# A change to a kernel

A Trainium2 kernel in Tile. Each change is traced through the code before it is run; then its result is given, and at the end why.

## The inputs

From the reference program:

~~~python
kernel_name = 'mk_adj_resnorm_d2_adj_512_c99611'
def setup_inputs(seed: int = 0):
    np.random.seed(seed)
    _w = jnp.asarray
    def _rec_inputs():
        import jax
        import jax.numpy as jnp
        _gk = jax.random.key(seed)
        x = -0.0002928 + 1 * jax.random.normal(jax.random.fold_in(_gk, 1), (128, 128, 512), jnp.float32)
        _a = jax.random.bernoulli(jax.random.fold_in(_gk, 2), 0.125, (128, 128, 128))
        adj = _a
        return x, adj
    x, adj = _rec_inputs()
    def _L0_gnn_setup():
        import jax, jax.numpy as jnp
        import numpy as np
        QUERY_DIM = 512
        HEADS = 4
        DIM_HEAD = 64
        INNER = HEADS * DIM_HEAD
        B, N = (4, 2048)
        key = jax.random.key(seed)
        ks = jax.random.split(key, 6)
        s = 1.0 / np.sqrt(QUERY_DIM)
        x = jax.random.normal(ks[0], (B, N, QUERY_DIM), dtype=jnp.float32)
        adjacency_mask = jax.random.randint(ks[1], (B, N, N), 0, 2) > 0
        Wq = jax.random.normal(ks[2], (QUERY_DIM, INNER), dtype=jnp.float32) * s
        Wk = jax.random.normal(ks[3], (QUERY_DIM, INNER), dtype=jnp.float32) * s
        Wv = jax.random.normal(ks[4], (QUERY_DIM, INNER), dtype=jnp.float32) * s
        Wo = jax.random.normal(ks[5], (INNER, QUERY_DIM), dtype=jnp.float32) * (1.0 / np.sqrt(INNER))
        bo = jnp.zeros((QUERY_DIM,), dtype=jnp.float32)
        return {'x': x, 'adjacency_mask': adjacency_mask, 'Wq': Wq, 'Wk': Wk, 'Wv': Wv, 'Wo': Wo, 'bo': bo}
    _L0_gnn_all = _L0_gnn_setup()
    _L0_gnn_in = {k: v for k, v in _L0_gnn_all.items() if k in ('Wq', 'Wk', 'Wv', 'Wo', 'bo', )}
    del _L0_gnn_all
    def _L1_gnn_setup():
        import jax, jax.numpy as jnp
        import numpy as np
        EMB = 512
        HEADS = 8
        HEAD_DIM = 64
        INNER = HEADS * HEAD_DIM
        B, S = (2, 2048)
        SCALE = HEAD_DIM ** (-0.5)
        MIN_SCORE = -1000000000.0
        LN_EPS = 1e-05
        key = jax.random.key(seed)
        ks = jax.random.split(key, 6)
        x = jax.random.normal(ks[0], (B, S, EMB), dtype=jnp.float32)
        graph_mask = jax.random.uniform(ks[1], (B, S, S)) < 0.05
        gamma = jnp.ones((EMB,), jnp.float32)
        beta = jnp.zeros((EMB,), jnp.float32)
        w_qkv = jax.random.normal(ks[2], (3 * INNER, EMB), jnp.float32) * EMB ** (-0.5)
        w_out = jax.random.normal(ks[3], (EMB, INNER), jnp.float32) * INNER ** (-0.5)
        b_out = jnp.zeros((EMB,), jnp.float32)
        return {'x': x, 'graph_mask': graph_mask, 'gamma': gamma, 'beta': beta, 'w_qkv': w_qkv, 'w_out': w_out, 'b_out': b_out}
    _L1_gnn_all = _L1_gnn_setup()
    _L1_gnn_in = {k: v for k, v in _L1_gnn_all.items() if k in ('gamma', 'beta', 'w_qkv', 'w_out', 'b_out', )}
    del _L1_gnn_all
    return {
        "x": x,
        "adj": adj,
        "L0_gnn_Wq": _L0_gnn_in["Wq"],
        "L0_gnn_Wk": _L0_gnn_in["Wk"],
        "L0_gnn_Wv": _L0_gnn_in["Wv"],
        "L0_gnn_Wo": _L0_gnn_in["Wo"],
        "L0_gnn_bo": _L0_gnn_in["bo"],
        "L1_gnn_gamma": _L1_gnn_in["gamma"],
        "L1_gnn_beta": _L1_gnn_in["beta"],
        "L1_gnn_w_qkv": _L1_gnn_in["w_qkv"],
        "L1_gnn_w_out": _L1_gnn_in["w_out"],
        "L1_gnn_b_out": _L1_gnn_in["b_out"],
    }
~~~

## The kernel

This version passes the check below.

~~~python
from contextlib import ExitStack
import numpy as np
import concourse.bass as bass
import concourse.tile as tile
from concourse import mybir
from concourse._compat import with_exitstack
from concourse.masks import make_identity
F32 = mybir.dt.float32
U8 = mybir.dt.uint8
AF = mybir.ActivationFunctionType
ALU = mybir.AluOpType
AX = mybir.AxisListType
PSUM = bass.MemoryType.PSUM
P = 128
D = 64
G = 2
EPS = 1e-5
NEG0 = -float(np.finfo(np.float32).max)
NEG1 = -1e9
SCALE = D ** -0.5
@with_exitstack
def kernel_body(ctx: ExitStack, tc: tile.TileContext, x, adj, wq, wk, wv, wo, bo,
                            gamma, beta, w_qkv, w_out, b_out, out):
    nc = tc.nc
    B, N, E = x.shape
    KC = E // P
    NG = B // G
    T = G * N
    INNER = (wq.shape[1], w_out.shape[1])
    HEADS = (INNER[0] // D, INNER[1] // D)
    const = ctx.enter_context(tc.tile_pool(name="const", bufs=1))
    one = ctx.enter_context(tc.tile_pool(name="one", bufs=1))
    two = ctx.enter_context(tc.tile_pool(name="two", bufs=2))
    three = ctx.enter_context(tc.tile_pool(name="three", bufs=3))
    six = ctx.enter_context(tc.tile_pool(name="six", bufs=6))
    dram = ctx.enter_context(tc.tile_pool(name="dram", bufs=2, space=bass.MemoryType.DRAM))
    ps_mm = ctx.enter_context(tc.tile_pool(name="ps_mm", bufs=4, space=PSUM))
    ps_st = ctx.enter_context(tc.tile_pool(name="ps_st", bufs=1, space=PSUM))
    ctx.enter_context(tc.manual_schedule())
    def mm_tile(name):
        return ps_mm.tile([P, 512], F32, tag="mm", name=name)
    later, latest = [], []
    def flush(what=later):
        while what:
            what.pop(0)()
    R, M = {}, {}
    spare = []
    def spare_rows(pool, tag, n):
        rows_n = pool.tile([P, n, E], F32, tag=tag, name=f"raw_{tag}_{len(spare)}")
        spare.extend(rows_n[:, i] for i in range(n))
    for i in range(4):
        spare_rows(six, "r", 2)
    for tag, n in (("qk1", 4), ("v1", 2), ("xT1", 2)):
        spare_rows(one, tag, n)
    def load(g):
        if g >= NG:
            return
        R[g] = six.tile([P, G, E], F32, tag="r", name=f"r_{g}")
        M[g] = six.tile([P, G, N], U8, tag="m", name=f"m_{g}")
        nc.sync.dma_start(R[g], x[g * G:(g + 1) * G].rearrange("b n e -> n b e"))
        nc.sync.dma_start(M[g], adj[g * G:(g + 1) * G].rearrange("b i j -> i b j"))
    R[0] = six.tile([P, G, E], F32, tag="r", name="r_0")
    M[0] = six.tile([P, G, N], U8, tag="m", name="m_0")
    for b in range(G):
        nc.sync.dma_start(R[0][:, b], x[b])
    ident = const.tile([P, P], F32, name="ident")
    make_identity(nc, ident)
    eye = const.tile([P, P], U8, name="eye")
    nc.vector.tensor_copy(eye, ident)
    mhalf = const.tile([P, 4], F32, name="mhalf")
    nc.gpsimd.memset(mhalf, -0.5)
    HF = INNER[0] // 2
    w0 = const.tile([P, KC, 2, 3, HF], F32, name="w0")
    ws0 = const.tile([P, 3, KC // 2, 3, HF], F32, name="ws0")
    for h in range(2):
        for i, w in enumerate((wq, wk, wv)):
            nc.sync.dma_start(w0[:, :, h, i, :], w[:, h * HF:(h + 1) * HF].rearrange("(c p) f -> p c f", p=P))
    nc.sync.dma_start(M[0], adj[:G].rearrange("b i j -> i b j"))
    load(1)
    wo0 = const.tile([P, INNER[0] // P, E], F32, name="wo0")
    nc.sync.dma_start(wo0, wo.rearrange("(c p) f -> p c f", p=P))
    bias0 = const.tile([P, E], F32, name="bias0")
    nc.sync.dma_start(bias0, bo[None, :].to_broadcast([P, E]))
    bias1 = const.tile([P, E], F32, name="bias1")
    w1 = const.tile([P, KC, 3 * INNER[1]], F32, name="w1")
    wo1 = const.tile([P, INNER[1] // P, E], F32, name="wo1")
    gb_raw = const.tile([2 * KC, P], F32, name="gb_raw")
    gb = const.tile([P, 2 * KC], F32, name="gb")
    setup = []
    def load_transposed(dst, src, name, scaled=0):
        rows, cols = src.shape
        raws = []
        for r in range(rows // P):
            raw = spare.pop(0)
            nc.sync.dma_start(raw, src[r * P:(r + 1) * P, :])
            raws.append(raw)
        def part(r):
            raw = raws[r]
            pt = mm_tile(f"{name}t_{r}")
            for c in range(cols // P):
                nc.tensor.transpose(pt[:, c * P:(c + 1) * P], raw[:, c * P:(c + 1) * P], ident)
            to = dst[:, :, r * P:(r + 1) * P]
            pt = pt.rearrange("p (c f) -> p c f", f=P)
            if r * P < scaled:
                nc.scalar.activation(to, pt, AF.Copy, scale=SCALE)
            elif r % 2:
                nc.scalar.copy(to, pt)
            else:
                nc.vector.tensor_copy(to, pt)
        setup.extend(lambda r=r: part(r) for r in range(rows // P))
    nc.sync.dma_start(gb_raw[:KC], gamma.rearrange("(c p) -> c p", p=P))
    nc.sync.dma_start(gb_raw[KC:], beta.rearrange("(c p) -> c p", p=P))
    def turn_gamma_beta():
        pt = mm_tile("gb_t")
        nc.tensor.transpose(pt[:, :2 * KC], gb_raw, ident[:2 * KC, :2 * KC])
        nc.vector.tensor_copy(gb, pt[:, :2 * KC])
    I1 = INNER[1]
    KH = KC // 2
    w1qk = w1[:, :, :2 * I1].rearrange("p c (t h f) -> p c t h f", t=2, h=2)
    w1v = w1[:, :, 2 * I1:].rearrange("p c (h f) -> p c h f", h=2)
    wsqk = const.tile([P, 3, KH, 2, I1 // 2], F32, name="wsqk")
    wsv = const.tile([P, 3, KH, I1 // 2], F32, name="wsv")
    def combine(eng, *sets):
        for n in range(4):
            for b11, b12, b21, b22, t2, t3, t4 in sets:
                o, a, b = ((b12, b12, b11), (t2, b22, b12), (t3, t2, b11), (t4, b21, t2))[n]
                eng.tensor_tensor(o, a, b, op=ALU.subtract)
    def weight_sums(w, ws):
        sets = []
        for c in range(KH):
            if w is w1qk:
                quarters = [w[:, d, :, h] for d in (c, KH + c) for h in range(2)]
            else:
                quarters = [w[:, d, h] for d in (c, KH + c) for h in range(2)]
            sets.append((*quarters, *(ws[:, i, c] for i in range(3))))
        combine(nc.vector, *sets)
    def weight_sums_0(eng, lo, hi):
        combine(eng, tuple(t.rearrange("p c t f -> p c (t f)") for t in (
            *(w0[:, c:c + KH, h, lo:hi] for c in (0, KH) for h in range(2)),
            *(ws0[:, i, :, lo:hi] for i in range(3)))))
    WSO = tuple(const.tile([P, 3, i // P // 2, E // 2], F32, name=f"wso{l}") for l, i in enumerate(INNER))
    def weight_sums_out(l):
        hk = INNER[l] // P // 2
        w = (wo0, wo1)[l]
        combine(nc.vector, (*(w[:, c:c + hk, h * E // 2:(h + 1) * E // 2] for c in (0, hk) for h in range(2)),
                            *(WSO[l][:, i] for i in range(3))))
    load_transposed(w1, w_qkv, "w_qkv", scaled=INNER[1])
    setup.append(turn_gamma_beta)
    load_transposed(wo1, w_out, "w_out")
    setup.append(setup.pop(-3))
    nc.sync.dma_start(bias1, b_out[None, :].to_broadcast([P, E]))
    WO = (wo0, wo1)
    RATIO, XT, QK, V, QKV = {}, {}, {}, {}, {}
    def put(t, name):
        scr = dram.tile(list(t.shape), F32, tag=name.split("_")[0], name=name)
        nc.sync.dma_start(scr, t)
        return scr
    def fetch(dst, scr):
        src = scr.rearrange("(a r) q x -> r q a x", r=32)
        for q in range(4):
            nc.sync.dma_start(dst[32 * q:32 * q + 32], src[:, q])
    SCR, RAW = {}, {}
    def turn(l, g):
        if not 0 <= g < NG:
            return
        t = one.tile([P, 4, G * KC * 32], F32, tag="turned", bufs=2, name=f"turned{l}_{g}")
        for b in range(G):
            nc.vector.transpose(t.rearrange("p a (b c i) -> p a b c i", b=G, c=KC)[:, :, b],
                                R[g][:, b].rearrange("p (c a i) -> p a c i", a=4, i=32))
        SCR[l] = put(t, f"scr{l}_{g}")
    def arrive(l, g):
        if not 0 <= g < NG:
            return
        RAW[l] = one.tile([P, 4, G, KC, 32], F32, tag="raw", name=f"raw{l}_{g}")
        fetch(RAW[l].rearrange("p a b c i -> p a (b c i)"), SCR[l])
    def transposed(g):
        xT = XT[0, g] = one.tile([P, KC, T], F32, tag="xT0", name=f"xT0_{g}")
        for b in range(G):
            pt = mm_tile(f"xt{g}_{b}")
            for c in range(KC):
                nc.tensor.transpose(pt[:, c * N:(c + 1) * N], R[g][:, b, c * P:(c + 1) * P], ident)
            (nc.scalar.copy, nc.vector.tensor_copy)[b](xT[:, :, b * N:(b + 1) * N],
                                                       pt.rearrange("p (c n) -> p c n", c=KC))
        if g > 0:
            sums(0, g)
    def in_order(g):
        if not 0 <= g < NG:
            return
        xT = XT[0, g] = one.tile([P, KC, T], F32, tag="xT0", name=f"xT0_{g}")
        for b in range(G):
            nc.scalar.copy(xT[:, :, b * N:(b + 1) * N].rearrange("p c (a j) -> p a c j", a=4),
                           RAW[0][:, :, b])
    def finish(g, half):
        if not 0 <= g < NG:
            return
        raw = RAW[1]
        if half == 0:
            XT[1, g] = one.tile([P, KC, T], F32, tag="xT1", name=f"xT1_{g}")
        xT = XT[1, g]
        for c in range(half * KH, (half + 1) * KH):
            nc.scalar.activation(xT[:, c, :].rearrange("p (b a j) -> p b a j", b=G, a=4),
                                 raw[:, :, :, c, :].rearrange("p a b j -> p b a j"),
                                 AF.Identity, bias=gb[:, KC + c:KC + c + 1], scale=gb[:, c:c + 1])
        if half == 1:
            sums(1, g)
    def finish_direct(g):
        xT = XT[1, g] = one.tile([P, KC, T], F32, tag="xT1", name=f"xT1_{g}")
        for b in range(G):
            pt = mm_tile(f"ht{g}_{b}")
            for c in range(KC):
                nc.tensor.transpose(pt[:, c * N:(c + 1) * N], R[g][:, b, c * P:(c + 1) * P], ident)
            for c in range(KC):
                o, i = xT[:, c, b * N:(b + 1) * N], pt[:, c * N:(c + 1) * N]
                scale, bias = gb[:, c:c + 1], gb[:, KC + c:KC + c + 1]
                if b == 0:
                    nc.scalar.activation(o, i, AF.Identity, bias=bias, scale=scale)
                else:
                    nc.vector.tensor_scalar(o, i, scale, bias, op0=ALU.mult, op1=ALU.add)
        sums(1, g)
    def sums(l, g):
        if not 0 <= g < NG:
            return
        xs = XS[l, g] = one.tile([P, 4, KH, N], F32, tag=f"xs{l}", name=f"xs{l}_{g}")
        halves_sums(xs, XT[l, g].rearrange("p (h c) (b n) -> p b h c n", h=2, b=2))
    def halves_sums(xs, a):
        s1, s2, s3, s4 = (xs[:, i] for i in range(4))
        for o, a0, a1, op in ((s1, a[:, 1, 0], a[:, 1, 1], ALU.add),
                              (s2, s1, a[:, 0, 0], ALU.subtract),
                              (s4, a[:, 0, 1], s2, ALU.subtract),
                              (s3, a[:, 0, 0], a[:, 1, 0], ALU.subtract)):
            nc.gpsimd.tensor_tensor(o, a0, a1, op=op)
    XS, ACC, EV = {}, {}, {}
    INTO = {1: ("a", True), 2: ("c", True), 6: ("a", False), 5: ("f", True), 7: ("a", False),
            4: ("a", False), 3: ("f", False)}
    def product(kind, g, i):
        if not 0 <= g < NG:
            return
        xT = XT[1, g].rearrange("p (h c) (b n) -> p b h c n", h=2, b=2)
        xs = XS[1, g]
        left = {1: xT[:, 0, 0], 2: xT[:, 0, 1], 3: xs[:, 3], 4: xT[:, 1, 1], 5: xs[:, 0],
                6: xs[:, 1], 7: xs[:, 2]}[i]
        w, ws = (w1qk, wsqk) if kind == "qk" else (w1v, wsv)
        def right(c):
            return {1: lambda: w[:, c, :, 0] if kind == "qk" else w[:, c, 0],
                    2: lambda: w[:, KH + c, :, 0] if kind == "qk" else w[:, KH + c, 0],
                    3: lambda: w[:, KH + c, :, 1] if kind == "qk" else w[:, KH + c, 1],
                    4: lambda: ws[:, 2, c], 5: lambda: w[:, c, :, 1] if kind == "qk" else w[:, c, 1],
                    6: lambda: ws[:, 0, c], 7: lambda: ws[:, 1, c]}[i]()
        which, first = INTO[i]
        if first and which == "c":
            ACC[kind, which] = mm_tile(f"{kind}{which}_{g}")
        elif first:
            ACC[kind, which] = ps_st.tile([P, 512], F32, tag=which, name=f"{kind}{which}_{g}")
        acc = ACC[kind, which]
        if kind == "qk":
            todo = [(acc[:, (t * 2 + j) * P:(t * 2 + j + 1) * P], right(c)[:, t, j * P:(j + 1) * P],
                     left[:, c], c) for t in range(2) for j in range(2) for c in range(KH)]
        else:
            todo = [(acc[:, :I1 // 2], left[:, c], right(c), c) for c in range(KH)]
        for n, (o, lhsT, rhs, c) in enumerate(todo):
            nc.tensor.matmul(o, lhsT, rhs, start=first and n == 0, stop=n == len(todo) - 1,
                             skip_group_check=True)
        taken(kind, g, i, acc)
    def taken(kind, g, i, acc):
        if i == 1:
            if kind == "qk":
                QK[1, g] = one.tile([P, 2 * I1 // P, T], F32, tag="qk1", name=f"qk1_{g}")
            else:
                V[1, g] = one.tile([P, G, I1], F32, tag="v1", name=f"v1_{g}")
        n = 512 if kind == "qk" else I1 // 2
        src = acc[:, :n]
        def whole(b, h):
            if kind == "qk":
                return QK[1, g].rearrange("p (t h j) n -> p t h j n", t=2, h=2)[:, :, h, :, b * N:(b + 1) * N]
            return V[1, g][:, b, h * n:(h + 1) * n]
        def like(ap, b, h):
            return ap.rearrange("p (t j n) -> p t j n", t=2, j=2) if kind == "qk" else ap
        if i in (1, 5, 6):
            e = one.tile([P, 512], F32, tag=f"e{i}", name=f"e{kind}{i}_{g}")[:, :n]
            EV[kind, i] = e
            nc.scalar.copy(e, src)
        elif i == 4:
            nc.scalar.copy(whole(1, 0), like(src, 1, 0))
        elif i in (2, 3, 7):
            b, h, e = {2: (0, 0, 1), 3: (0, 1, 6), 7: (1, 1, 5)}[i]
            nc.vector.tensor_add(whole(b, h), like(src, b, h), like(EV[kind, e], b, h))
    def product_0(g, *which):
        if not 0 <= g < NG:
            return
        xT = XT[0, g].rearrange("p (h c) (b n) -> p b h c n", h=2, b=2)
        xs = XS[0, g]
        for i in which:
            left = {1: xT[:, 0, 0], 2: xT[:, 0, 1], 3: xs[:, 3], 4: xT[:, 1, 1], 5: xs[:, 0],
                    6: xs[:, 1], 7: xs[:, 2]}[i]
            right = {1: w0[:, :KH, 0], 2: w0[:, KH:, 0], 3: w0[:, KH:, 1], 4: ws0[:, 2],
                     5: w0[:, :KH, 1], 6: ws0[:, 0], 7: ws0[:, 1]}[i]
            bank, first = INTO[i]
            if i == 1:
                QKV[g] = two.tile([P, G, 2, 3, P], F32, tag="qkv0", name=f"qkv0_{g}")
            if first and bank == "c":
                ACC[0, bank] = mm_tile(f"c0_{g}")
            elif first:
                ACC[0, bank] = ps_st.tile([P, 512], F32, tag=f"{bank}0", name=f"{bank}0_{g}")
            acc = ACC[0, bank]
            todo = [(t, c) for t in range(3) for c in range(KH)]
            for n, (t, c) in enumerate(todo):
                lhsT, rhs = (right[:, c, t], left[:, c]) if t < 2 else (left[:, c], right[:, c, t])
                nc.tensor.matmul(acc[:, t * P:(t + 1) * P], lhsT, rhs, start=first and n == 0,
                                 stop=n == len(todo) - 1, skip_group_check=True)
            src = acc[:, :3 * P]
            def whole(b, h):
                return QKV[g][:, b, h].rearrange("p t n -> p (t n)")
            if i in (1, 5, 6):
                EV[0, i] = one.tile([P, 512], F32, tag=f"e{i}", name=f"e0_{i}_{g}")[:, :3 * P]
                nc.scalar.copy(EV[0, i], src)
            elif i == 4:
                nc.scalar.copy(whole(1, 0), src)
            else:
                b, h, e = {2: (0, 0, 1), 3: (0, 1, 6), 7: (1, 1, 5)}[i]
                nc.vector.tensor_add(whole(b, h), src, EV[0, e])
    def plain_0(*what):
        xT = XT[0, 0]
        for kind, i in what:
            acc = mm_tile(f"plain_{kind}{i}")[:, :2 * P]
            for c in range(KC):
                lhsT, rhs = ((xT[:, c, i * N:(i + 1) * N], w0[:, c, :, 2]) if kind == 2 else
                             (w0[:, c, i, kind], xT[:, c]))
                nc.tensor.matmul(acc, lhsT, rhs, start=c == 0, stop=c == KC - 1)
            acc = acc.rearrange("p (x n) -> p x n", x=2)
            if kind == 0:
                nc.scalar.activation(QKV[0][:, :, i, 0], acc, AF.Copy, scale=SCALE)
            elif kind == 1:
                nc.vector.tensor_copy(QKV[0][:, :, i, 1], acc)
            else:
                nc.scalar.copy(QKV[0][:, i, :, 2], acc)
    def out_product(l, g, *which):
        if not 0 <= g < NG:
            return
        aT = AT[l, g]
        hk = INNER[l] // P // 2
        w, ws = WO[l], WSO[l]
        EH = E // 2
        for i in which:
            sums_at = {3: 3, 5: 0, 6: 1, 7: 2}
            left = (SO[l, g][:, sums_at[i]] if i in sums_at else
                    {1: aT[:, 0, :hk], 2: aT[:, 0, hk:], 4: aT[:, 1, hk:]}[i])
            right = {1: w[:, :hk, :EH], 2: w[:, hk:, :EH], 3: w[:, hk:, EH:], 4: ws[:, 2],
                     5: w[:, :hk, EH:], 6: ws[:, 0], 7: ws[:, 1]}[i]
            bank, first = INTO[i]
            if first and bank == "c":
                ACC["o", bank] = mm_tile(f"oc{l}_{g}")
            elif first:
                ACC["o", bank] = ps_st.tile([P, 512], F32, tag=(bank, f"{bank}0")[l == 1 or g >= NG - 2],
                                          name=f"o{bank}{l}_{g}")
            acc = ACC["o", bank][:, :EH]
            for c in range(hk):
                nc.tensor.matmul(acc, left[:, c], right[:, c], start=first and c == 0, stop=c == hk - 1,
                                 skip_group_check=True)
            b, h = {1: (0, 0), 2: (0, 0), 6: (0, 1), 3: (0, 1), 5: (1, 1), 7: (1, 1), 4: (1, 0)}[i]
            part = R[g][:, b, h * EH:(h + 1) * EH]
            nc.vector.tensor_add(part, acc, part)
    SM, TOTAL, NMAX, PT, AT, SO = {}, {}, {}, {}, {}, {}
    K0, K1 = HEADS[0] // 2, HEADS[1] // 2
    PARTS = (0, 1, 2)
    def group_of(s, part):
        g = s - (3 if part else 1)
        return g if 0 <= g < NG else None
    def scores(s):
        made = {}
        for part in PARTS:
            g = group_of(s, part)
            if g is None:
                continue
            if part == 1:
                ps = [ps_st.tile([P, 512], F32, tag=t, name=f"sc{part}_{g}_{t}") for t in ("a0", "f0")]
            else:
                ps = [mm_tile(f"sc{part}_{g}_{i}") for i in range(2)]
            ps = [x.rearrange("p (k n) -> p k n", n=N) for x in ps]
            if part == 0:
                for b in range(G):
                    for h in range(HEADS[0]):
                        r = slice((h % 2) * D, (h % 2 + 1) * D)
                        q_, k_ = (QKV[g][r, b, h // 2, i, :] for i in range(2))
                        nc.tensor.matmul(ps[h % 2][:, b * K0 + h // 2, :], q_, k_, start=True, stop=True)
            else:
                t = slice((part - 1) * N, part * N)
                for h in range(HEADS[1]):
                    r = slice((h % 2) * D, (h % 2 + 1) * D)
                    q_, k_ = (QK[1, g][r, i * K1 + h // 2, t] for i in range(2))
                    nc.tensor.matmul(ps[h % 2][:, h // 2, :], q_, k_, start=True, stop=True)
            made[part] = ps
        return made
    def with_self(g):
        if 0 <= g < NG:
            nc.vector.tensor_tensor(M[g], M[g], eye[:, None, :].to_broadcast([P, G, N]), op=ALU.max)
    def cleared(s, *parts):
        for part in parts:
            if group_of(s, part) is not None:
                sm = SM[part] = one.tile([P, 2, K1, N], F32, tag=f"sm{part}", name=f"sm{part}_{s}")
                nc.gpsimd.memset(sm, NEG1 if part else NEG0)
    def masked(made, s, *parts):
        for part in parts:
            g = group_of(s, part)
            if g is None:
                continue
            for i in range(2):
                if part == 0:
                    mask = M[g][:, :, None, :].to_broadcast([P, G, K0, N])
                    o, sc = (x.rearrange("p (b k) n -> p b k n", b=G) for x in (SM[0][:, i], made[0][i]))
                else:
                    mask = M[g][:, part - 1, None, :].to_broadcast([P, K1, N])
                    o, sc = SM[part][:, i], made[part][i]
                nc.vector.copy_predicated(o, mask, sc)
    def maxima(s, *parts):
        for part in parts:
            if group_of(s, part) is not None:
                NMAX[part] = one.tile([P, 2, K1], F32, tag=f"nmax{part}", name=f"nmax{part}_{s}")
                nc.vector.tensor_reduce(NMAX[part], SM[part], AX.X, ALU.max, negate=True)
                TOTAL[part] = one.tile([P, 2, K1], F32, tag=f"total{part}", name=f"total{part}_{s}")
    def exps(s, part, *halves):
        if group_of(s, part) is None:
            return
        sm, nmax, total = SM[part], NMAX[part], TOTAL[part]
        for i in halves:
            for k in range(K1):
                nc.scalar.activation(sm[:, i, k, :], sm[:, i, k, :], AF.Exp, bias=nmax[:, i, k:k + 1],
                                     accum_out=total[:, i, k:k + 1])
    def normalised(s, *parts):
        for part in parts:
            if group_of(s, part) is None:
                continue
            rec = one.tile([P, 2, K1], F32, tag=f"rec{part}", name=f"rec{part}_{s}")
            nc.vector.reciprocal(rec, TOTAL[part])
            nc.gpsimd.tensor_tensor(SM[part], SM[part], rec[:, :, :, None].to_broadcast([P, 2, K1, N]),
                                    op=ALU.mult)
    def turned_tile(s, part):
        pT = PT[group_of(s, part), part] = one.tile([P, 4, 2 * K1, 32], F32, tag=f"pT{part}",
                                                    name=f"pT{part}_{s}")
        return pT
    def blocks(s, *parts):
        for part in parts:
            if group_of(s, part) is not None:
                t = one.tile([P, 4, 2 * K1 * 32], F32, tag="turned", bufs=2, name=f"turnedp{part}_{s}")
                nc.vector.transpose(t.rearrange("p q (h r) -> p q h r", r=32),
                                    SM.pop(part).rearrange("p i k (q r) -> p q (i k) r", r=32))
                SCR["p", part] = put(t, f"scrp{part}_{s}")
    def probs_arrive(s, *parts):
        for part in parts:
            if group_of(s, part) is not None:
                fetch(turned_tile(s, part).rearrange("p a h i -> p a (h i)"), SCR.pop(("p", part)))
    def blocks_direct(s, *parts):
        for part in parts:
            if group_of(s, part) is None:
                continue
            sm, pT = SM.pop(part), turned_tile(s, part)
            for i in range(2):
                pt = mm_tile(f"pt{part}_{s}_{i}")
                for k in range(K1):
                    nc.tensor.transpose(pt[:, k * N:(k + 1) * N], sm[:, i, k, :], ident)
                (nc.scalar.copy, nc.vector.tensor_copy)[i](
                    pT[:, :, i * K1:(i + 1) * K1, :].rearrange("p a h r -> p h a r"),
                    pt.rearrange("p (h a r) -> p h a r", h=K1, a=4))
    def attend(s, *parts):
        for part in parts or PARTS:
            l = min(part, 1)
            g = s - (2, 4)[l]
            if not 0 <= g < NG:
                continue
            K = (K0, K1)[l]
            if part != 2:
                AT[l, g] = one.tile([P, G, K, N], F32, tag=f"aT{l}", name=f"aT{l}_{g}")
            pT = PT.pop((g, part))
            if part == 2:
                pm = mm_tile(f"av{part}_{g}")
            else:
                pm = ps_st.tile([P, 512], F32, tag="af"[part], name=f"av{part}_{g}")
            pm = pm.rearrange("p (k n) -> p k n", n=N)
            for b in range(G) if l == 0 else (part - 1,):
                for h in range(HEADS[l]):
                    i, kk = h % 2, h // 2
                    at = b * K0 + kk if l == 0 else kk
                    v = (QKV[g][:, b, kk, 2, i * D:(i + 1) * D] if l == 0
                         else V[1, g][:, b, h * D:(h + 1) * D])
                    nc.tensor.matmul(pm[i * D:(i + 1) * D, at, :].rearrange("p (a r) -> p a r", r=32), v,
                                     pT[:, :, i * K1 + at, :], start=True, stop=True)
            if l == 0:
                nc.scalar.copy(AT[l, g].rearrange("p b k n -> p (b k) n"), pm)
            else:
                nc.scalar.copy(AT[l, g][:, part - 1], pm)
    def out_sums(l, g):
        if not 0 <= g < NG:
            return
        K = HEADS[l] // 2
        so = SO[l, g] = one.tile([P, 4, K // 2, N], F32, tag=("so", "xs0")[l], name=f"so{l}_{g}")
        halves_sums(so, AT[l, g].rearrange("p b (h c) n -> p b h c n", h=2))
    def addend(l, g):
        if not 0 <= g < NG:
            return
        if l == 1:
            for b in range(G):
                nc.scalar.activation(R[g][:, b], R[g][:, b], AF.Copy, scale=RATIO[g][:, b:b + 1])
        nc.gpsimd.tensor_tensor(R[g], R[g], (bias0, bias1)[l][:, None, :].to_broadcast([P, G, E]),
                                op=ALU.add)
    MV = {}
    def stats(l, g, b):
        if not 0 <= g < NG:
            return
        if b == 0:
            MV[l, g] = two.tile([P, G, nc.vector.BN_AGGR_DIM], F32, tag="mv", name=f"mv{l}_{g}")
        st = three.tile([P, nc.vector.BN_STATS_DIM], F32, tag="st", name="st")
        nc.vector.bn_stats(st, R[g][:, b])
        nc.vector.bn_aggr(MV[l, g][:, b], st)
        if b == G - 1:
            roots(l, g)
    def power(l, g, var, n, plus, times=1.0):
        ve = two.tile([P, G], F32, tag=f"ve{n}", name=f"ve{l}{n}_{g}")
        nc.gpsimd.tensor_scalar(ve, var, times, plus, op0=ALU.mult, op1=ALU.add)
        root = two.tile([P, G], F32, tag=f"root{n}", name=f"root{l}{n}_{g}")
        nc.gpsimd.tensor_tensor(root, ve, mhalf[:, :G], op=ALU.pow)
        return ve, root
    def roots(l, g):
        mv = MV[l, g]
        if l == 0:
            ve1, root = power(l, g, mv[:, :, 1], 1, EPS * EPS, 1.0 + EPS)
        else:
            ve1, root = power(l, g, mv[:, :, 1], 1, EPS)
        shift = two.tile([P, G], F32, tag="shift", name=f"shift{l}_{g}")
        nc.gpsimd.tensor_tensor(shift, mv[:, :, 0], root, op=ALU.mult)
        nc.gpsimd.tensor_scalar_mul(shift, shift, -1.0)
        def ratios():
            ratio = RATIO[g] = three.tile([P, G], F32, tag="ratio", bufs=5, name=f"ratio_{g}")
            _, root0 = power(l, g, mv[:, :, 1], 0, EPS)
            nc.gpsimd.tensor_tensor(ratio, ve1, root, op=ALU.mult)
            nc.gpsimd.tensor_tensor(ratio, ratio, root0, op=ALU.mult)
        def norms():
            for b in range(G):
                nc.scalar.activation(R[g][:, b], R[g][:, b], AF.Identity, bias=shift[:, b:b + 1],
                                     scale=root[:, b:b + 1])
            if l == 1:
                nc.sync.dma_start(out[g * G:(g + 1) * G].rearrange("b n e -> n b e"), R[g])
        later.append(norms)
        if l == 0:
            latest.append(ratios)
    def whole_again():
        part = wo1[:, :K1 // 2, E // 2:]
        nc.vector.tensor_add(part, part, wo1[:, :K1 // 2, :E // 2])
    def out_plain(g, b, *steps):
        n = E // 2
        if 0 in steps:
            ACC["op", b] = ps_st.tile([P, 512], F32, tag=("a0", "f0")[b], name=f"op_{b}")
        acc = ACC["op", b]
        for i in steps:
            h = slice(i * n, (i + 1) * n)
            for c in range(K1):
                nc.tensor.matmul(acc[:, h], AT[1, g][:, b, c], wo1[:, c, h], start=i == 0 and c == 0,
                                 stop=c == K1 - 1, skip_group_check=True)
    def norm_plain(g, b):
        row = R[g][:, b]
        n = E // 2
        acc = ACC["op", b]
        st = two.tile([P, 2, nc.vector.BN_STATS_DIM], F32, tag="st_last", name=f"st_last{b}")
        for i in range(2):
            h = slice(i * n, (i + 1) * n)
            nc.vector.tensor_add(row[:, h], acc[:, h], row[:, h])
            nc.vector.bn_stats(st[:, i], row[:, h])
        mv = two.tile([P, nc.vector.BN_AGGR_DIM], F32, tag="mv", name=f"mv_last{b}")
        nc.vector.bn_aggr(mv, st)
        ve, root = (two.tile([P, 1], F32, tag=t, name=f"{t}_last{b}") for t in ("ve1", "root1"))
        nc.gpsimd.tensor_scalar(ve, mv[:, 1:2], 1.0, EPS, op0=ALU.mult, op1=ALU.add)
        nc.gpsimd.tensor_tensor(root, ve, mhalf[:, :1], op=ALU.pow)
        nc.vector.tensor_scalar(row, row, mv[:, 0:1], root, op0=ALU.subtract, op1=ALU.mult)
        nc.sync.dma_start(out[g * G + b], row)
    def v(g, *which):
        for i in which:
            product("v", g, i)
    def qk(g, *which):
        for i in which:
            product("qk", g, i)
    def prepare(n):
        for _ in range(min(n, len(setup))):
            setup.pop(0)()
    def opening():
        QKV[0] = two.tile([P, G, 2, 3, P], F32, tag="qkv0", name="qkv0_0")
        cleared(1, 0)
        transposed(0)
        plain_0((0, 0), (1, 0), (0, 1), (1, 1), (2, 0))
        for h in range(2):
            nc.scalar.activation(w0[:, :, h, 0, :], w0[:, :, h, 0, :], AF.Copy, scale=SCALE)
        weight_sums_0(nc.gpsimd, 0, 2)
        made = scores(1)
        plain_0((2, 1))
        masked(made, 1, 0)
        maxima(1, 0)
        transposed(1)
        weight_sums_0(nc.vector, 2, 3)
        exps(1, 0, 0)
        product_0(1, 1, 2)
        exps(1, 0, 1)
        prepare(2)
        load(2)
        normalised(1, 0)
        product_0(1, 6, 5)
        prepare(2)
        weight_sums_out(0)
        addend(0, 0)
        product_0(1, 7)
        blocks_direct(1, 0)
        cleared(2, 0)
        prepare(2)
        product_0(1, 3)
        prepare(4)
        product_0(1, 4)
        transposed(2)
    def step(s):
        direct = s in (2, 3)
        made = scores(s)
        load(s + 1)
        if s > 2:
            in_order(s)
            sums(0, s)
        masked(made, s, 0, 1, 2)
        attend(s)
        maxima(s, 0)
        if s > 3:
            maxima(s, 1)
        out_sums(0, s - 2)
        exps(s, 0, 0)
        product_0(s, 1)
        exps(s, 0, 1)
        out_product(0, s - 2, 1, 2, 5)
        if s == 3:
            maxima(s, 1)
        maxima(s, 2)
        product_0(s, 2)
        normalised(s, 0)
        out_product(0, s - 2, 6, 3)
        exps(s, 1, 0)
        stats(0, s - 2, 0)
        product_0(s, 6)
        exps(s, 1, 1)
        out_product(0, s - 2, 7)
        product_0(s, 5)
        out_product(0, s - 2, 4)
        stats(0, s - 2, 1)
        exps(s, 2, 0)
        product_0(s, 7)
        exps(s, 2, 1)
        normalised(s, 1)
        product_0(s, 3)
        blocks(s, 0)
        flush()
        product_0(s, 4)
        if direct:
            prepare(len(setup) - (s == 2))
        else:
            turn(1, s - 2)
        out_sums(1, s - 4)
        v(s - 3, 1, 2)
        out_product(1, s - 4, 1)
        if not direct:
            arrive(1, s - 2)
        blocks(s, 1)
        probs_arrive(s, 0)
        v(s - 3, 6, 5)
        out_product(1, s - 4, 2)
        normalised(s, 2)
        v(s - 3, 7, 3)
        turn(0, s + 1)
        v(s - 3, 4)
        flush(latest)
        cleared(s + 1, 0, 1)
        if direct:
            finish_direct(s - 2)
        else:
            finish(s - 2, 0)
        if s == 2:
            weight_sums(w1qk, wsqk)
            prepare(1)
        out_product(1, s - 4, 6, 5)
        if not direct:
            finish(s - 2, 1)
        out_product(1, s - 4, 7, 3, 4)
        blocks(s, 2)
        probs_arrive(s, 1)
        stats(1, s - 4, 0)
        stats(1, s - 4, 1)
        arrive(0, s + 1)
        probs_arrive(s, 2)
        cleared(s + 1, 2)
        addend(0, s - 1)
        with_self(s - 2)
        qk(s - 2, 1, 2, 6)
        flush()
        qk(s - 2, 5)
        addend(1, s - 3)
        qk(s - 2, 7, 3, 4)
        if s == 2:
            weight_sums(w1v, wsv)
        if s == 3:
            weight_sums_out(1)
    def closing(s):
        made = scores(s)
        masked(made, s, 0, 1, 2)
        attend(s)
        out_sums(0, s - 2)
        out_sums(1, s - 4)
        maxima(s, 0, 1)
        v(s - 3, 1, 2)
        exps(s, 0, 0)
        out_product(0, s - 2, 1)
        v(s - 3, 6)
        exps(s, 0, 1)
        out_product(0, s - 2, 2, 5)
        maxima(s, 2)
        v(s - 3, 5)
        exps(s, 1, 0)
        out_product(0, s - 2, 6, 3)
        normalised(s, 0)
        v(s - 3, 7)
        exps(s, 1, 1)
        out_product(0, s - 2, 7)
        stats(0, s - 2, 0)
        v(s - 3, 3)
        out_product(0, s - 2, 4)
        stats(0, s - 2, 1)
        v(s - 3, 4)
        out_product(1, s - 4, 1, 2)
        flush()
        exps(s, 2, 0)
        normalised(s, 1)
        blocks(s, 0)
        out_product(1, s - 4, 6, 5)
        finish_direct(s - 2)
        exps(s, 2, 1)
        flush(latest)
        out_product(1, s - 4, 7, 3, 4)
        blocks(s, 1)
        normalised(s, 2)
        probs_arrive(s, 0, 1)
        stats(1, s - 4, 0)
        stats(1, s - 4, 1)
        qk(s - 2, 1)
        cleared(s + 1, 0, 1)
        blocks(s, 2)
        probs_arrive(s, 2)
        cleared(s + 1, 2)
        addend(0, s - 1)
        addend(1, s - 3)
        with_self(s - 2)
        qk(s - 2, 2, 6)
        flush()
        qk(s - 2, 5, 7, 3, 4)
    def last():
        s = NG + 2
        made = scores(s)
        masked(made, s, 1)
        maxima(s, 1)
        attend(s)
        exps(s, 1, 0)
        masked(made, s, 2)
        maxima(s, 2)
        v(s - 3, 1)
        exps(s, 1, 1)
        out_product(1, s - 4, 1, 2)
        exps(s, 2, 0, 1)
        out_sums(1, s - 4)
        normalised(s, 1)
        v(s - 3, 2, 6)
        addend(1, s - 3)
        v(s - 3, 5)
        out_product(1, s - 4, 6, 5)
        whole_again()
        normalised(s, 2)
        v(s - 3, 7)
        blocks_direct(s, 1)
        v(s - 3, 3)
        out_product(1, s - 4, 7, 3)
        stats(1, s - 4, 0)
        out_product(1, s - 4, 4)
        v(s - 3, 4)
        attend(s + 1, 1)
        stats(1, s - 4, 1)
        blocks_direct(s, 2)
        flush()
        out_plain(NG - 1, 0, 0)
        attend(s + 1, 2)
        out_plain(NG - 1, 0, 1)
        norm_plain(NG - 1, 0)
        out_plain(NG - 1, 1, 0, 1)
        norm_plain(NG - 1, 1)
    opening()
    for s in range(2, NG):
        step(s)
    closing(NG)
    closing(NG + 1)
    last()
_INS = ['x', 'adj', 'L0_gnn_Wq', 'L0_gnn_Wk', 'L0_gnn_Wv', 'L0_gnn_Wo', 'L0_gnn_bo', 'L1_gnn_gamma',
        'L1_gnn_beta', 'L1_gnn_w_qkv', 'L1_gnn_w_out', 'L1_gnn_b_out']
_OUTS = [((128, 128, 512), 'float32')]
def kernel(**inputs):
    import numpy as _np
    import concourse.bacc as _bacc
    import concourse.tile as _tile
    from concourse import mybir as _mybir
    from concourse.bass_utils import run_bass_kernel_spmd as _run
    nc = _bacc.Bacc("TRN2", target_bir_lowering=False, num_devices=1)
    arrays, args = {}, []
    for name in _INS:
        a = _np.ascontiguousarray(inputs[name])
        arrays[f"in_{name}_dram"] = a
        args.append(nc.dram_tensor(f"in_{name}_dram", a.shape, _mybir.dt.from_np(a.dtype), kind="ExternalInput").ap())
    for i, (shape, dtype) in enumerate(_OUTS):
        dt = _mybir.dt.from_np(_np.dtype(dtype))
        args.append(nc.dram_tensor(f"out_{i}_dram", shape, dt, kind="ExternalOutput").ap())
    with _tile.TileContext(nc) as tc:
        kernel_body(tc, *args)
    r = _run(nc, [arrays], core_ids=[0])
    got = tuple(r.results[0][f"out_{i}_dram"] for i in range(len(_OUTS)))
    return got[0]
~~~

## The check

Each version is built for the chip and then run in the instruction-level simulator with its race detector on. The run must end, and the outputs must be finite and agree with the reference within bounds. A version can fail by a data race, a semaphore race, a deadlock, NaN or inf, wrong values, a read of memory that it has not written, or a refusal by the build. The simulator fills memory that was never written with NaN and refuses most reads of bytes that still belong to an earlier tile. Tile gives a tile its slot at its first write; tiles of one tag take their slots in the order in which the code first writes them, while other ready work may be reordered; a deadlock over slots is found when the kernel is built.

## Change 1, to the kernel above

~~~diff
--- before.py
+++ after.py
@@ -125,15 +125,15 @@
             for b11, b12, b21, b22, t2, t3, t4 in sets:
                 o, a, b = ((b12, b12, b11), (t2, b22, b12), (t3, t2, b11), (t4, b21, t2))[n]
                 eng.tensor_tensor(o, a, b, op=ALU.subtract)
-    def weight_sums(w, ws):
+    def weight_sums(eng, w, ws, *cs):
         sets = []
-        for c in range(KH):
+        for c in cs:
             if w is w1qk:
                 quarters = [w[:, d, :, h] for d in (c, KH + c) for h in range(2)]
             else:
                 quarters = [w[:, d, h] for d in (c, KH + c) for h in range(2)]
             sets.append((*quarters, *(ws[:, i, c] for i in range(3))))
-        combine(nc.vector, *sets)
+        combine(eng, *sets)
     def weight_sums_0(eng, lo, hi):
         combine(eng, tuple(t.rearrange("p c t f -> p c (t f)") for t in (
             *(w0[:, c:c + KH, h, lo:hi] for c in (0, KH) for h in range(2)),
@@ -607,6 +607,7 @@
         blocks_direct(1, 0)
         cleared(2, 0)
         prepare(2)
+        weight_sums(nc.gpsimd, w1qk, wsqk, 0)
         product_0(1, 3)
         prepare(4)
         product_0(1, 4)
@@ -627,11 +628,14 @@
         exps(s, 0, 0)
         product_0(s, 1)
         exps(s, 0, 1)
+        if s == 3:
+            product_0(s, 2)
         out_product(0, s - 2, 1, 2, 5)
         if s == 3:
             maxima(s, 1)
         maxima(s, 2)
-        product_0(s, 2)
+        if s != 3:
+            product_0(s, 2)
         normalised(s, 0)
         out_product(0, s - 2, 6, 3)
         exps(s, 1, 0)
@@ -674,7 +678,7 @@
         else:
             finish(s - 2, 0)
         if s == 2:
-            weight_sums(w1qk, wsqk)
+            weight_sums(nc.vector, w1qk, wsqk, 1)
             prepare(1)
         out_product(1, s - 4, 6, 5)
         if not direct:
@@ -695,7 +699,7 @@
         addend(1, s - 3)
         qk(s - 2, 7, 3, 4)
         if s == 2:
-            weight_sums(w1v, wsv)
+            weight_sums(nc.vector, w1v, wsv, 0, 1)
         if s == 3:
             weight_sums_out(1)
     def closing(s):
~~~

### Trace

1. Hunks in the diff's order.
 - `weight_sums(eng, w, ws, *cs)` now takes an engine and a list of chunk indices. It touches `w1` in place (the `b12` quarter) and `wsqk` or `wsv`.
 - `opening` gains `weight_sums(nc.gpsimd, w1qk, wsqk, 0)` after the third `prepare(2)` and before `product_0(1, 3)`.
 - `step` at s == 3 issues `product_0(s, 2)` before `out_product(0, s - 2, 1, 2, 5)`; other s keep the old place. It touches tag `mm`, tile `e1` and `QKV[3]`.
 - At s == 2 the `w1qk` call shrinks to chunk 1 on `nc.vector`.
 - At s == 2 the `w1v` call names chunks 0 and 1 on `nc.vector`.

2. Signature hunk. With E = 512, KC = 4 and KH = 2, the old loop covered c = 0, 1. The new calls cover `w1qk` with 0 (opening) and 1 (s == 2), and `w1v` with 0, 1. Each chunk is handled exactly once, so `b12 = b12 - b11` is not applied twice. `w is w1qk` still receives the same Python object. Coverage is complete.

3. GpSimd operands. `combine(nc.gpsimd, ...)` issues `eng.tensor_tensor(o, a, b, op=ALU.subtract)` on `w1` and `wsqk`, both from pool `const` in SBUF and both F32. For c = 0 each operand is [P, 2, 256]: `w[:, 0, :, h]`, `w[:, 2, :, h]` and `ws[:, i, 0]`. PSUM, which the Trainium skill's GPSIMD page bars to GpSimd, is not involved. Partitions come from dim 0 over all 128. The operands are legal.

4. Question: who has written the `w1` columns that the moved call reads? `w1qk = w1[:, :, :2 * I1].rearrange("p c (t h f) -> p c t h f", t=2, h=2)` with I1 = 512 covers columns 0..1023, in blocks of 256:
 - t=0,h=0: columns 0..255
 - t=0,h=1: columns 256..511
 - t=1,h=0: columns 512..767
 - t=1,h=1: columns 768..1023

 The writer is `part(r)`: `to = dst[:, :, r * P:(r + 1) * P]`, so part r writes columns 128r..128r+127 of all four chunks. Covering columns 0..1023 needs parts 0 to 7.

5. Order of `setup`. `load_transposed(w1, w_qkv, "w_qkv", ...)` comes first; `w_qkv` has 1536 rows, so entries 0..11 are parts 0..11. Then come `turn_gamma_beta` and four `wo1` parts, and `setup.append(setup.pop(-3))` moves the second `wo1` part to the end. That rotation does not touch the first twelve entries.

6. Count of the parts run in `opening` before the new line.
 - `prepare(2)` after `exps(1, 0, 1)`: parts 0 and 1, columns 0..255.
 - `prepare(2)` after `product_0(1, 6, 5)`: parts 2 and 3, columns 256..511.
 - `prepare(2)` after `cleared(2, 0)`: parts 4 and 5, columns 512..767.
 - Then `weight_sums(nc.gpsimd, w1qk, wsqk, 0)`.
 - Only afterwards `product_0(1, 3)` and `prepare(4)`: parts 6, 7, 8, 9.

 Six parts have run, and eight are needed. No other line writes `w1`: the one other candidate is `combine` itself. Columns 768..1023 are unwritten when the call is issued.

7. Which operands fall on those columns? For c = 0, `b12 = w[:, 0, :, 1]` takes t = 0 and t = 1, so it spans columns 256..511 and 768..1023 of chunk 0. The first instruction, `(b12, b12, b11)`, therefore reads 256 unwritten columns on every partition. `b22 = w[:, 2, :, 1]` has the same hole in chunk 2, read by `(t2, b22, b12)`. `b11` and `b21` use h = 0, columns 0..255 and 512..767, and are written.

8. Could ordering rescue the read? The body enters `tc.manual_schedule()`, and the dependency tracking works from the accesses in program order: parts 6 and 7 come later than this read and write, so they become writers that must follow it. That tracking does not make a reader wait for a write that is traced after it. `w1` already has its slot from part 0's write, so this is not a slot deadlock; the bytes are the tile's own and simply never filled.

9. What follows from that read. In columns 768..1023 `b12` becomes filler minus `b11`, which is NaN. The `t2`, `t3` and `t4` halves at t = 1 of `wsqk[:, :, 0]` become NaN as well. Then `prepare(4)` overwrites chunk 0's columns 768..1023 with the raw transposed weights, so `b12` loses its subtraction there, while `wsqk` keeps NaN, since the s == 2 call now rewrites only chunk 1. `qk(s - 2, 1, 2, 6)` would then multiply `ws[:, 0, 0]` into `acc` and reach `QK[1, 0]`. The unwritten read comes first; the NaN is its result.

10. The moved `product_0(3, 2)`. Its `EV[0, 1]` and `QKV[3]` are made by `product_0(s, 1)` just above, and `XT[0, 3]` by `in_order(s)`. Accumulator `c` is a fresh `mm_tile` under `ACC[0, "c"]`, whereas `out_product` uses `ACC["o", "c"]`; the keys differ. Each is read at once by a `nc.vector.tensor_add`, and the `mm` score tiles were read by `masked(...)` earlier, so the four slots turn over. Its bank `c` is separate from the open group in `a0` of products 1, 6, 7 and 4, so no `first_mm` clears another group. This hunk closes.

11. The two s == 2 vector calls. Before `weight_sums(nc.vector, w1qk, wsqk, 1)` the line `prepare(len(setup) - (s == 2))` runs all parts but one, so `w1` is whole there, and the last entry is a `wo1` part. `weight_sums(nc.vector, w1v, wsv, 0, 1)` reads columns 1024..1535, parts 8..11, also done. Both are sound.

12. Weighing. One fault stands, certain on every schedule: the new GpSimd subtraction reads columns 768..1023 of `w1` two parts before they are written. It is met in `opening`, ahead of any NaN reaching a result. Because unwritten bytes hold NaN, the same fault could be reported as NaN, which ranks second. The forecast is a failure on reading memory that was never written.

Verdict before the run: it reads memory that it has not written, or goes out of bounds (chance of passing: 2 in 100).

### Result

The version read memory that it had not written, or went out of bounds.

~~~text
RuntimeError: Attempt to read data for sbuf tensor w1_118 (id: 25) accessed memory that's partially uninitialized
~~~

## Trying a fix

Steps 6 and 7 found this fault: `w1_118` in the message is `w1`, and "partially uninitialized" fits columns 768..1023 of `b12`. The repair must put parts 6 and 7 before the subtraction; issuing it after `prepare(4)` keeps it on GpSimd in `opening`.

~~~diff
--- before.py
+++ after.py
@@ -608,7 +608,7 @@
         cleared(2, 0)
         prepare(2)
-        weight_sums(nc.gpsimd, w1qk, wsqk, 0)
         product_0(1, 3)
         prepare(4)
+        weight_sums(nc.gpsimd, w1qk, wsqk, 0)
         product_0(1, 4)
         transposed(2)
~~~

After `prepare(4)` ten parts have run, so columns 0..1279 of `w1` are written, and the call needs 0..1023. Parts 10 and 11 touch only `w1v` columns. No PSUM tile waits on the GpSimd call, so no slot cycle appears, and `setup` counts stay unchanged. The remaining risk is the earlier `product_0(3, 2)`, hidden so far; its `mm` tile and its operands look ready, so it weighs little. Chance of passing: 93 in 100.

The patched version passed the check.

The run confirms that the moved call reads only filled columns; the patched version was not run on a chip. The fault is cured, and no GpSimd work is passed, so that engine's order stands. "No PSUM tile waits on the GpSimd call" is false: in `step` at s == 2, the matmuls of `qk` product 6, which write a PSUM tile, read `wsqk` chunk 0. Raising the third `prepare(2)` to four would also put parts 6 and 7 before the call; it was not run. No run tested the `product_0(3, 2)` hunk alone.

## Why change 1 failed

The rule comes from the code: `part(r)` fills 128 columns of `w1`, so the query and key columns need parts 0 to 7. `weight_sums(w1qk, wsqk)` was protected by its place in `step` at s == 2, after the ten parts of `opening`. A chip would be harmed too (not run): the sums would use stale bytes, and parts 6 and 7 would overwrite the t = 1 half of `b12` with weights never reduced by `b11`.

The trace in hindsight. Steps 6 and 7 decided it, and both recount the same. The result settles the doubt in step 12 between an unwritten read and NaN: the read was reported first. Step 8 rests on how the builder orders a read traced before its writer; the message agrees with it, though it does not show the mechanism. The NaN path of step 9 was not run. Steps 10 and 11 closed the other hunks; the patched version keeps those lines unchanged and passed.

To carry over. When a read of a tile is moved ahead of work that fills the tile piece by piece from a queue, count the pieces already popped at the new place and compare their columns with every operand, strided halves included.
